# A change to a kernel

A Trainium2 kernel in raw Bass. Each change is traced through the code before it is run; then its result is given, and at the end why.

## The inputs

The reference program's inputs, by name, type and shape:

~~~text
x: float32 [4, 512, 256]
ctx_1024: float32 [4, 512, 256]
g_xattn: float32 [1]
g_ffn: float32 [1]
L0_xattn_Wq: float32 [256, 256]
L0_xattn_bq: float32 [256]
L0_xattn_Wk: float32 [256, 256]
L0_xattn_bk: float32 [256]
L0_xattn_Wv: float32 [256, 256]
L0_xattn_bv: float32 [256]
L0_xattn_Wo: float32 [256, 256]
L0_xattn_bo: float32 [256]
L0_ffn_w_router: float32 [256, 8]
L0_ffn_fc1_w: float32 [8, 256, 512]
L0_ffn_fc2_w: float32 [8, 256, 256]
L0_ffn_gate_w: float32 [256, 512]
L0_ffn_up_w: float32 [256, 512]
L0_ffn_down_w: float32 [512, 256]
~~~

## The kernel

This version passes the check below. Parts that the changes do not touch are left out, as marked.

~~~python
from contextlib import ExitStack
import concourse.bass as bass
from concourse import mybir
P = 128
ALU = mybir.AluOpType
ACT = mybir.ActivationFunctionType
AX = mybir.AxisListType
F32 = mybir.dt.float32
F32R = mybir.dt.float32r
U32 = mybir.dt.uint32
I32 = mybir.dt.int32
def flamingo_layer(nc, x, ctxT, g_xattn, g_ffn, WqT, bq, WkT, bk, WvT, bv, WoT, bo,
                   w_router, fc1_w, fc2_w, gate_w, up_w, down_w, out):
    B, S, D = x.shape
    H = 16
    DK = D // H
    T = B * S
    NT = T // P
    TB = S // P
    DC = D // P
# ... lines 21 to 25 left out
    G = 4
    NG = H // G
    GROUPS = B * NG
    TERMS = 3
    Q_PART = [0, 1, 0]
    K_PART = [0, 0, 1]
    UNIT = 2 * TERMS
    HALF = P // 2
    KS = TERMS * DK
    KM = KS + 2
    VW = 2 * DK
    VS = DK + 1
    VROW = (H - 1) * VS + VW
    UR = 32
# ... lines 40 to 44 left out
    UN = 3
    FIRST_MIXED = 2 * UN
# ... lines 47 to 52 left out
    TURNED = GROUPS - 2
# ... lines 54 to 60 left out
    with ExitStack() as stack:
        def sb(name, shape, dt=F32):
            return stack.enter_context(nc.sbuf_tensor(name, shape, dt))
        def sem(name):
            return stack.enter_context(nc.semaphore(name))
        def sems(name, n):
            return [sem(f"{name}{i}") for i in range(n)]
        ident = sb("ident", [P, P])
        before = sb("before", [P, P])
        ones = sb("ones", [P, P])
        W = {n: sb(f"w_{n}", [P, DC, D]) for n in "qkvo"}
# ... lines 72 to 99 left out
        PS = stack.enter_context(nc.psum_tensor("PS", [P, 8, 512], F32))
        fc1 = R3[:, :].rearrange("p (c e n) -> p c e n", c=DC, e=E)
        XN = R2[:, 0:2048].rearrange("p (s t d) -> p s t d", s=2, t=TB)
        XNT = R2[:, 2048:4096].rearrange("p (s c n) -> p s c n", s=2, c=DC)
        CT = R2[:, 4096:6144].rearrange("p (s c n) -> p s c n", s=2, c=DC)
        QP = R3[:, 4096:8192].rearrange("p (j a n) -> p j a n", j=4, a=2)
        QS = [QK[:, 1024 * g:1024 * (g + 1)].rearrange("p (h n) -> p h n", h=2) for g in range(NG)]
        KST = [QK[:, 4096 + 1024 * g:4096 + 1024 * (g + 1)].rearrange("p (h n) -> p h n", h=2) for g in range(NG)]
        PT = R2[:, :].rearrange("p (k h n) -> p k h n", k=TB, h=G)
        VA = R4[:, 0:NT * VROW].rearrange("p (t w) -> p t w", t=NT)
        PART = [R3[:, 2560 + 512 * n:2560 + 512 * (n + 1)] for n in range(TB - 1)]
# ... lines 111 to 116 stand in the diff
        SCALE = sb("SCALE", [P, 2, G * TB])
        SCALES = W["v"][:, :, :].rearrange("p c d -> p (c d)")
        CTX = CH[:, :, :].rearrange("p t d -> p (t d)")[:, 24:24 + TURNED // 2 * S].rearrange("p (n s) -> p n s", s=S)
        LAST = W["k"][:, :, :].rearrange("p c d -> p (c d)").rearrange("p (q w) -> p q w", q=TB)
# ... lines 121 to 123 left out
        HS = R1[:, 4096:8192].rearrange("p (s c n) -> p s c n", s=2, c=IC)
        XG = R4[:, 3072:3072 + UN * DT].rearrange("p (s d) -> p s d", s=UN)
        XGT = R4[:, 768:1536].rearrange("p (s d) -> p s d", s=UN)
        HE = R4[:, 1536:2304].rearrange("p (s d) -> p s d", s=UN)
        HET = R4[:, 2304:3072].rearrange("p (s d) -> p s d", s=UN)
# ... lines 129 to 174 left out
        w_in = {n: sem(f"w_in_{n}") for n in ("q", "k", "v", "o", "router", "shared", "fc1", "fc2", "bias", "small")}
        x_in = sems("x_in", B)
        ct_in = sems("ct_in", 2)
        const_ready, consts, units_io = sem("const_ready"), sem("consts"), sem("units_io")
        fu1_dve, fu1_act, fu2_dve, fu2_act = (sem(n) for n in ("fu1_dve", "fu1_act", "fu2_dve", "fu2_act"))
        scaled = sem("scaled")
        ln_stats, ln_mv, ln_ve, ln_rstd = sem("ln_stats"), sem("ln_mv"), sem("ln_ve"), sem("ln_rstd")
        xn_ready, xt_done, xnt_ready = sem("xn_ready"), sem("xt_done"), sem("xnt_ready")
        qk_done, v_done = sem("qk_done"), sem("v_done")
        wq_scaled = sem("wq_scaled")
        high_ready, low_ready, full_ready = sem("high_ready"), sem("low_ready"), sem("full_ready")
        qp_out = sems("qp_out", 4)
        va_ready = sem("va_ready")
        bv_ready, bvo_done, bo_scaled = sem("bv_ready"), sem("bvo_done"), sem("bo_scaled")
        va_ones = sem("va_ones")
# ... lines 190 to 196 stand in the diff
        ot_t, rden_ready, ctx_ready = sem("ot_t"), sem("rden_ready"), sem("ctx_ready")
        ctx_in, den_in, scale_out = sems("ctx_in", 2), sems("den_in", 2), sems("scale_out", 2)
        scale_ready, scale_in, ctx_scaled = sem("scale_ready"), sems("scale_in", 2), sem("ctx_scaled")
        ct_t, wo_done, x1_ready = (sem(n) for n in ("ct_t", "wo_done", "x1_ready"))
        ctt_ready, h2t_ready = sems("ctt_ready", DC), sems("h2t_ready", DC)
        wr_zero, lt_done, lt_ready = sem("wr_zero"), sem("lt_done"), sem("lt_ready")
        tg_bo_ready, x_biased = sem("tg_bo_ready"), sem("x_biased")
        h2_ready, h2_t, lg_done, lg_ready = (sem(n) for n in ("h2_ready", "h2_t", "lg_done", "lg_ready"))
        dve_route, chosen, ranked, placed = sem("dve_route"), sem("chosen"), sem("ranked"), sem("placed")
        counted, table_ready, gap_ready, exp_sc = sem("counted"), sem("table_ready"), sem("gap_ready"), sem("exp_sc")
        tokens_in, token_of, dest_ready, combined = (sem(n) for n in ("tokens_in", "token_of", "dest_ready", "combined"))
        zero_ready, zero_out, padded, scattered = sem("zero_ready"), sem("zero_out"), sem("padded"), sem("scattered")
        gu_done, silu_ready, hs_ready, down_done, base_ready = (sem(n) for n in ("gu_done", "silu_ready", "hs_ready", "down_done", "base_ready"))
        xg_in = sems("xg_in", UN)
        xg_t, xgt_ready, h1_done, se_ready, he_ready, he1 = (sem(n) for n in ("xg_t", "xgt_ready", "h1_done", "se_ready", "he_ready", "he1"))
        he_t, het_ready, y_done, y_ready = (sem(n) for n in ("he_t", "het_ready", "y_done", "y_ready"))
        y_out = sems("y_out", UN)
        ga_in = sems("ga_in", B)
        tile_ready, out_done = sem("tile_ready"), sem("out_done")
# ... lines 216 to 221 left out
        def rows_in(j):
            return sum(16 * UP if mixed(i) else 16 for i in range(j % UN, j + 1, UN))
        def table_column(j):
            return WHOLE + MIXED_AT.index(j) if mixed(j) else WHOLE_AT.index(j)
        def units(m):
# ... lines 227 to 233 stand in the diff
            qt, r = m // 2, m % 2
            return i, (h, r, qt), 2 * TB * r + TB * h + qt
        def maxima(tiles):
            return min(tiles, EARLY) + max(tiles - EARLY, 0) // 2
        TURNS = []
        for n in range(STEPS):
            TURNS += [("score", n, 0), ("score", n, 1)]
# ... lines 241 to 248 stand in the diff
        TURNS.append(("sums", STEPS - 1))
        TURN_OF = {name: turn for turn, name in enumerate(TURNS)}
        def ring_bank(*name):
            return (TURN_OF[name] + 2) % 4
        def smax_schedule(i, kt):
            s = 4 * i + EARLY // TB + kt
            return s if s < GROUPS * G else None
        BE = B - 2
        COMBINED = ((0, 0, 0, 8), (2, 2, 2, 2))
        TAIL = TB * GROUPS - 6
        WARM = 16
        USERS = [("wo", 0, 0), ("wo", 0, 1), ("wo", 1, 0), ("wo", 1, 1), ("h2_t", 0, 0), ("h2_t", 0, 1), ("wo", 2, 0),
# ... lines 261 to 264 left out
        def bank(kind, b, part=0):
            return 4 + USERS.index((kind, b, part)) % 3
# ... lines 267 to 272 left out
        def down_bank(b, t):
            return 6 + t // 2 if b < B - 1 else 4 + t
# ... lines 275 to 282 stand in the diff
            return maxima(users[-1] + 1 if users[-1] < EARLY else users[-1] + 2 - users[-1] % 2) if users else 0
        def v_bank(b, h):
            return ((0, 6), (6, 7), (6, 0))[b][h]
        def ctt(b, c):
            n = DC * b + c
            return CTX[:, n, :] if n < TURNED // 2 else CTT
# ... lines 289 to 291 left out
        def _(sp):
            sp.dma_start(CT[:, 0, :, :], ctxT[:, 0:S].rearrange("(c p) n -> p c n", p=P)).then_inc(ct_in[0], 16)
            sp.dma_start(W["k"][:, :, :], WkT.rearrange("(c p) n -> p c n", p=P)).then_inc(w_in["k"], 16)
            sp.dma_start(W["q"][:, :, :], WqT.rearrange("(c p) n -> p c n", p=P)).then_inc(w_in["q"], 16)
            sp.dma_start(CT[:, 1, :, :], ctxT[:, S:2 * S].rearrange("(c p) n -> p c n", p=P)).then_inc(ct_in[1], 16)
# ... lines 297 to 304 left out
            sp.dma_start(W["o"][:, :, :], WoT.rearrange("(c p) n -> p c n", p=P)).then_inc(w_in["o"], 16)
            def store_parts(b):
                for j in range(4):
                    dst = k_scr if j < 2 else q_scr
                    sp.wait_ge(low_ready, 4 * b + j + 1)
                    sp.dma_start(dst[b, :, (j % 2) * P:(j % 2 + 1) * P, :].rearrange("a p n -> p a n"), QP[:, j, :, :])\
                      .then_inc(qp_out[j], 16)
            def parts_stored(b):
                for j in range(4):
                    sp.wait_ge(qp_out[j], 16 * (b + 1))
            def load_group(i, pieces=range(UNIT)):
                b, g = divmod(i, NG)
                if i >= NG:
                    for r in range(2):
                        sp.wait_ge(st_done[r], G // 2 * TB * (i - NG + 1))
                else:
                    sp.wait_ge(kones, g + 1)
                rows = slice(g * G * DK, (g + 1) * G * DK)
                for piece in pieces:
                    t, r = divmod(piece, 2)
                    at = slice(HALF * r + t * DK, HALF * r + (t + 1) * DK)
                    sp.dma_start(QS[g][at, :, :].bitcast(F32),
                                 q_scr[b, Q_PART[t], rows, :].rearrange("(h r d) n -> r d h n", r=2, d=DK)[r])\
                      .then_inc(ld_group[g], 16)
                    sp.dma_start(KST[g][at, :, :].bitcast(F32),
# ... lines 330 to 336 stand in the diff
            def load_sums(i):
# ... lines 338 to 342 left out
            def load_scale(i):
                sp.wait_ge(scale_out[i % 2], times(i))
                if i == 0:
                    sp.wait_ge(v_done, 2 * B)
# ... lines 347 to 349 left out
            def load_expert(e):
                e = slice(e, e + 1)
# ... lines 352 to 357 left out
            EXPERTS_AT = {GROUPS - NG: (0,), GROUPS - 2: (1, 2)}
            store_parts(0)
            parts_stored(0)
            load_group(0)
            store_parts(1)
            load_group(1)
            store_parts(2)
            load_group(2)
            load_max(0)
# ... lines 367 to 386 stand in the diff
                    sp.wait_ge(wr_zero, 1)
                    sp.dma_start(wr[:, :, 0:E], w_router.rearrange("(c p) n -> p c n", p=P)).then_inc(w_in["router"], 16)
                if i == 4:
                    parts_stored(B - 1)
                for e in EXPERTS_AT.get(i, ()):
                    load_expert(e)
                if i == GROUPS - 1:
# ... lines 394 to 396 left out
            load_scale(TURNED - 1)
            for e in range(3, E):
                if e == 5:
                    sp.wait_ge(summed, (TB - 1) * GROUPS)
# ... lines 401 to 455 left out
        def _(pool):
# ... lines 457 to 483 left out
            def rstd_first(b):
                pool.wait_ge(ln_ve, b + 1)
                sl = slice(b * TB, (b + 1) * TB)
# ... lines 487 to 489 left out
            for g in range(NG):
# ... lines 491 to 493 left out
            rstd_first(3)
# ... lines 495 to 505 stand in the diff
                nc.gpsimd.tensor_scalar(bv_wide[:, c, :], ones[:, :], bv_col[:, c:c + 1], None, ALU.mult).then_inc(bv_ready, 1)
# ... lines 507 to 510 left out
            def rest_of_parts(b, j):
                pool.wait_ge(full_ready, 4 * (b - 2) + j + 1)
                pool.wait_ge(low_ready, 4 * b + j)
                nc.gpsimd.tensor_tensor(QP[:, j, 1, :], QP[:, j, 1, :], QP[:, j, 0, :], ALU.subtract).then_inc(low_ready, 1)
            def rstd_second(b):
                pool.wait_ge(ln_ve, B + b + 1)
                sl = slice(b * TB, (b + 1) * TB)
# ... lines 518 to 521 left out
            def scale_context(n):
                for h in range(2):
                    pool.wait_ge(ctx_in[h], 16 * G * (n + 1))
                    pool.wait_ge(scale_in[h], 16 * (n + 1))
                nc.gpsimd.tensor_tensor(CTX[:, n, :], CTX[:, n, :], SCALES, ALU.mult).then_inc(ctx_scaled, 1)
# ... lines 527 to 543 left out
            nc.gpsimd.iota(unit_io[:, 1, :], [[UR, UP * MIXED]], base=0, channel_multiplier=0,
                           allow_small_or_imprecise_dtypes=True).then_inc(units_io, 1)
# ... lines 546 to 561 stand in the diff
                    at = G * DK * (i % 2) + DK * j
                    pool.dma_start(CTX[at:at + DK, i // 2, :], OT[i % 2][P // G * j:P // G * j + DK, :]).then_inc(ctx_in[i % 2], 16)
            def add_part(i, kt):
# ... lines 565 to 581 stand in the diff
            scale_context(TURNED // 2 - 2)
            rstd_second(1)
            add_part(TURNED + 1, 1)
            scale_context(TURNED // 2 - 1)
            add_part(TURNED + 1, 2)
            add_part(TURNED + 1, 3)
# ... lines 588 to 601 left out
        def _(act):
            act.dma_start(W["v"][:, :, :], WvT.rearrange("(c p) n -> p c n", p=P)).then_inc(w_in["v"], 16)
# ... lines 604 to 606 left out
            def v_copy(b, at_bank, h):
                act.wait_ge(v_done, 2 * b + h + 1)
                at = slice(b * TB + 2 * h, b * TB + 2 * h + 2)
                nc.scalar.copy(VA[:, at, 0:H * VS].rearrange("p t (h w) -> p t h w", w=VS)[:, :, :, 0:DK],
                               at_bank.rearrange("p (t h w) -> p t h w", t=2, w=DK)).then_inc(va_ready, 1)
# ... lines 612 to 619 left out
            for c in range(DC):
                nc.scalar.activation(W["q"][:, c, :], W["q"][:, c, :], ACT.Copy, scale=0.25).then_inc(wq_scaled, 1)
            def xnt_copy(b):
                if b >= 2:
                    act.wait_ge(qk_done, 4 * (b - 1))
                for c in range(DC):
                    act.wait_ge(xt_done, 2 * b + c + 1)
                    nc.scalar.copy(XNT[:, b % 2, c, :], PS[:, c, :]).then_inc(xnt_ready, 1)
            def bias_of(j):
                return bias_sc[:, 1 - j // 2, j % 2:j % 2 + 1]
            def first_part(b, j):
# ... lines 631 to 633 left out
                nc.scalar.activation(QP[:, j, 0, :].bitcast(F32R), PS[:, qk_bank(b, j), :], ACT.Identity, bias=bias_of(j),
                                     scale=1.0).then_inc(high_ready, 1)
# ... lines 636 to 646 stand in the diff
            for b in range(B):
                if b == 2:
                    for h in range(2):
                        v_copy(b, PS[:, v_bank(b, h), :], h)
# ... lines 651 to 656 left out
                if b == 0:
                    xnt_copy(0)
                    v_copy(1, PS[:, v_bank(1, 0), :], 0)
# ... lines 660 to 667 stand in the diff
                if b == 0:
                    v_copy(1, PS[:, v_bank(1, 1), :], 1)
            def sums_copy(n):
                i, kt = divmod(n, TB)
                act.wait_ge(pv_done, n + 1)
                if kt == 0 and 2 <= i < TURNED + 2:
# ... lines 674 to 677 left out
                nc.scalar.copy(PART[kt - 1] if kt else OT[i % 2], PS[:, ring_bank("sums", n), :]).then_inc(sums_out, 1)
            def h2t_first(b):
                act.wait_ge(h2_t, 2 * b + 1)
                nc.scalar.copy(H2T[:, 0, b * S:(b + 1) * S], PS[:, bank("h2_t", b, 0), :]).then_inc(h2t_ready[0], 1)
            for i in range(GROUPS):
                for kt in range(TB):
                    for j in range(G):
                        act.wait_ge(st_done[j % 2], G // 2 * (TB * i + kt) + j // 2 + 1)
                        if i:
# ... lines 687 to 700 stand in the diff
            def silu(b, c):
                n = IC * b + c
# ... lines 703 to 719 left out
            nc.scalar.copy(XGT[:, 0, :], PS[:, 0, 0:D]).then_inc(xgt_ready, 1)
            def hidden_copy(j, u):
                act.wait_ge(he_t, j + 1)
                nc.scalar.copy(HET[:, u, :], PS[:, 4, 0:IE]).then_inc(het_ready, 1)
# ... lines 724 to 739 left out
            for j in range(SLOTS):
# ... lines 741 to 749 left out
                m, at = divmod(j - (FIRST_MIXED - UN), UN)
# ... lines 751 to 760 left out
        def _(dve):
# ... lines 762 to 776 left out
            def one_max(n):
                i, _, at = max_tile(n)
                dve.wait_ge(smax_done[n % 2], n // 2 + 1)
                nc.vector.tensor_reduce(nmax[:, i % 2, at:at + 1], PS[:, smax_bank(n), :], AX.X,
                                        ALU.max, negate=True).then_inc(max_ready, 1)
            early = iter(range(EARLY))
            def early_max(count):
                for _ in range(count):
                    one_max(next(early))
            def two_max(n):
                i, _, at = max_tile(n)
                for r in range(2):
# ... lines 789 to 794 stand in the diff
                                               scalar=bias_sc[:, 1 - j // 2, j % 2:j % 2 + 1], in1=QP[:, j, 0, :],
                                               op0=ALU.add, op1=ALU.subtract).then_inc(low_ready, 1)
# ... lines 797 to 815 left out
            statistics_x(3)
            rest(1, 1)
# ... lines 818 to 826 stand in the diff
                    dve.wait_ge(scale_out[i % 2], times(i - 2))
                nc.vector.reciprocal(SCALE[:, i % 2, :], DENS[:, i % 2, :]).then_inc(scale_ready, 1)
            def denominators(i):
                dve.wait_ge(ot_t, i - TURNED + 1)
                if i >= TURNED + 2:
                    dve.wait_ge(ctx_ready, i - TURNED - 1)
                o = PS[:, 7, :].rearrange("p (q h w) -> p q h w", q=TB, h=G)
                nc.vector.reciprocal(rden[:, i % 2, :, :], o[:, :, :, DK]).then_inc(rden_ready, 1)
            def head_out(i):
                dve.wait_ge(rden_ready, i - TURNED + 1)
                o = PS[:, 7, :].rearrange("p (q h w) -> p q h w", q=TB, h=G)
                nc.vector.tensor_tensor(
                    LAST[:, :, (i - TURNED) * G * DK:(i - TURNED + 1) * G * DK].rearrange("p q (h w) -> p q h w", h=G),
                    o[:, :, :, 0:DK], rden[:, i % 2, :, :].unsqueeze(3).to_broadcast([P, TB, G, DK]),
                    ALU.mult).then_inc(ctx_ready, 1)
            def bias_row():
                dve.wait_ge(bo_scaled, 1)
                dve.wait_ge(bvo_done, 1)
                nc.vector.scalar_tensor_tensor(out=tg_bo[:, :], in0=PS[:, 3, 0:D], scalar=tg[:, 0:1], in1=tg_bo[:, :],
                                               op0=ALU.mult, op1=ALU.add).then_inc(tg_bo_ready, 1)
# ... lines 847 to 984 left out
            def tail(n):
# ... lines 986 to 1002 left out
                if n == 5:
                    place(0)
# ... lines 1005 to 1012 stand in the diff
                    t = smax_schedule(i, kt)
# ... lines 1014 to 1020 stand in the diff
                        if kt == 1 and h == 1 and i > TURNED:
                            head_out(i - 1)
                    tail(TB * i + kt - TAIL)
            logits_turned(1)
            denominators(GROUPS - 1)
            head_out(GROUPS - 1)
# ... lines 1027 to 1094 left out
            for j in range(SLOTS):
# ... lines 1096 to 1107 left out
                m, at = divmod(j - (FIRST_MIXED - UN), UN)
# ... lines 1109 to 1138 left out
        def _(pe):
            mm = nc.tensor.matmul
# ... lines 1141 to 1144 left out
            def rows_transpose(b):
                for c in range(DC):
                    pe.wait_ge(xn_ready, TB * (b + 1))
                    if b:
                        pe.wait_ge(xnt_ready, 2 * b)
                    pe.wait_ge(va_ready, 2 * b if b == B - 1 else 1)
                    for t in range(TB):
                        last = nc.tensor.transpose(PS[:, c, t * P:(t + 1) * P], XN[:, b % 2, t, c * P:(c + 1) * P], ident[:, :])
                    last.then_inc(xt_done, 1)
            def scores_for_max(n):
                i, (h, r, qt), _ = max_tile(n)
                b, g = divmod(i, NG)
                if n % (G * TB) == 0:
                    pe.wait_ge(ld_group[g], 16 * 2 * UNIT * (b + 1))
                at = slice(HALF * r, HALF * r + KS)
                if n == 0:
# ... lines 1161 to 1167 stand in the diff
                   start=True, stop=True).then_inc(smax_done[n % 2], 1)
            def turn_free(*name):
                if TURN_OF[name] < 4:
                    return
# ... lines 1172 to 1191 stand in the diff
                    scores_for_max(next(early))
            def value_rows(b, h, tiles=(0, 1)):
# ... lines 1194 to 1197 left out
                if b == 2 and h == 1:
                    pe.wait_ge(xnt_ready, 2 * b + 1)
                for t in (2 * h + n for n in tiles):
                    for c in range(DC):
                        last = mm(PS[:, v_bank(b, h), (t % 2) * D:(t % 2 + 1) * D], CT[:, b % 2, c, t * P:(t + 1) * P],
                                  W["v"][:, c, :], start=(c == 0), stop=(c == DC - 1))
                    if t % 2:
                        last.then_inc(v_done, 1)
            def chunk(b, j):
                if j == 2:
# ... lines 1208 to 1213 stand in the diff
                if j < 2:
                    pe.wait_ge(w_in["k"], 16)
                else:
                    pe.wait_ge(wq_scaled, DC)
                w, src = (W["k"], CT) if j < 2 else (W["q"], XNT)
                for c in range(DC):
# ... lines 1220 to 1227 stand in the diff
                pe.wait_ge(w_in["o"], 16)
                pe.wait_ge(full_ready, 6)
                for c in range(DC):
                    last = mm(PS[:, 3, 0:D], bv_wide[:, c, :], W["o"][:, c, :], start=(c == 0), stop=(c == DC - 1))
                last.then_inc(bvo_done, 1)
# ... lines 1233 to 1243 left out
            for b in range(1, B):
# ... lines 1245 to 1250 left out
                    rows_transpose(b + 1)
                chunk(b, 2)
# ... lines 1253 to 1267 stand in the diff
                pe.wait_ge(exp_done, G * (n + 1))
                turn_free("sums", n)
                if n == 0:
                    pe.wait_ge(va_ready, 2 * (B - 1))
                if n == TB * NG * (B - 1):
                    pe.wait_ge(va_ready, 2 * B)
                for j in range(G):
                    last = mm(PS[32 * j:32 * j + VW, ring_bank("sums", n), :], VA[:, b * TB + kt, (g * G + j) * VS:(g * G + j) * VS + VW], PT[:, kt, j, :],
                              start=True, stop=True, tile_position=(0, 32 * j))
                last.then_inc(pv_done, 1)
            def out_transpose(i):
                pe.wait_ge(summed, (TB - 1) * (i + 1))
                pe.wait_ge(max_ready, maxima(G * TB * GROUPS))
                wait(pe, ctx_ready, i - TURNED)
                for qt in range(TB):
                    last = nc.tensor.transpose(PS[:, 7, qt * P:(qt + 1) * P], OT[i % 2][:, qt * P:(qt + 1) * P], ident[:, :])
                last.then_inc(ot_t, 1)
            def bank_free(kind, b, part=0):
                n = USERS.index((kind, b, part))
                if n < 3:
                    pe.wait_ge(max_ready, maxima(G * TB * GROUPS))
                    return
                kind, b, part = USERS[n - 3]
# ... lines 1291 to 1300 left out
            def last_transpose():
                pe.wait_ge(ctx_ready, GROUPS - TURNED)
                bank_free("ctx_t", B - 1, 1)
                for t in range(TB):
                    last = nc.tensor.transpose(PS[:, bank("ctx_t", B - 1, 1), t * P:(t + 1) * P], LAST[:, t, :], ident[:, :])
                last.then_inc(ct_t, 1)
            def out_projection(b, halves=(0, 1)):
# ... lines 1308 to 1311 left out
                for h in halves:
                    bank_free("wo", b, h)
                    for t in range(2):
                        for c in range(DC):
                            last = mm(PS[:, bank("wo", b, h), t * D:(t + 1) * D],
# ... lines 1317 to 1319 left out
            def h2_transpose(b):
                pe.wait_ge(h2_ready, TB * (b + 1))
                for c in range(DC):
                    bank_free("h2_t", b, c)
                    for t in range(TB):
                        last = nc.tensor.transpose(PS[:, bank("h2_t", b, c), t * P:(t + 1) * P],
                                                   CH[:, b * TB + t, c * P:(c + 1) * P], ident[:, :])
                    last.then_inc(h2_t, 1)
            def router(b):
# ... lines 1329 to 1332 left out
                for t in range(TB):
                    for c in range(DC):
                        last = mm(PS[32 * t:32 * (t + 1), bank("router", b), 0:P], wr[:, c, :],
# ... lines 1336 to 1338 left out
            def router_rows(b):
                pe.wait_ge(lt_ready, b + 1)
                nc.tensor.transpose(PS[:, bank("router", b), P:2 * P], LT[:, b % 2, :], ident[:, :]).then_inc(lg_done, 1)
            def rank(b):
                sl = slice(b * TB, (b + 1) * TB)
                at = PS[:, bank("rank", b), 0:TB * E]
# ... lines 1345 to 1347 left out
                mm(at, ones[:, :], PRE[:, sl, :].rearrange("p t e -> p (t e)"), start=False, stop=True).then_inc(ranked, 1)
            def tail(n):
# ... lines 1350 to 1362 left out
                    h2_transpose(1)
# ... lines 1364 to 1370 stand in the diff
                pe.wait_ge(m_in[i % 2], 32 * (i // 2 + 1))
                if i < NG:
                    pe.wait_ge(kones, g + 1)
                def scores(kt, j):
# ... lines 1375 to 1377 left out
                    if n == 2:
                        pe.wait_ge(full_ready, 8)
                    turn_free("score", TB * i + kt, j)
                    h, r = divmod(j, 2)
                    at = slice(HALF * r, HALF * r + KM)
                    mm(PS[:, ring_bank("score", TB * i + kt, j), :], KST[g][at, h, kt * P:(kt + 1) * P], QS[g][at, h, :],
                       start=True, stop=True).then_inc(st_done[r], 1)
                for kt in range(TB):
# ... lines 1386 to 1389 left out
                    scores(kt, 1)
# ... lines 1391 to 1402 stand in the diff
                    elif i:
                        values(i - 1, TB - 1)
                    if kt == 1 and i > TURNED:
                        out_transpose(i - 1)
                    tail(TB * i + kt - TAIL)
            values(GROUPS - 1, TB - 1)
            def gate_or_up(b, c, k):
                n = IC * b + c
                if k == 0:
# ... lines 1412 to 1418 stand in the diff
                        for d in range(DC):
# ... lines 1420 to 1423 left out
                for d in range(DC):
                    last = mm(PS[:, gu_bank(n, k), :], w[:, d, c * P:(c + 1) * P], H2T[:, d, b * S:(b + 1) * S],
                              start=(d == 0), stop=(d == DC - 1))
                if k == 1:
                    last.then_inc(gu_done, 1)
# ... lines 1429 to 1431 left out
            def down_part(b, c, t):
# ... lines 1433 to 1435 left out
                last = mm(PS[:, down_bank(b, t), half * D:(half + 1) * D], HS[:, b % 2, c, t * P:(t + 1) * P],
                          wdown[:, c, :], start=(c == 0 and half == 0), stop=(c == IC - 1), skip_group_check=True)
                if c == IC - 1 and (t % 2 or b == B - 1):
                    last.then_inc(down_done, 1)
# ... lines 1440 to 1492 left out
            def transpose_rows(j):
# ... lines 1494 to 1496 left out
                for c in range(DC):
                    last = nc.tensor.transpose(PS[:, 0, c * P:(c + 1) * P], XG[:, u, c * P:(c + 1) * P], ident[:, :])
                last.then_inc(xg_t, 1)
            def transpose_hidden(j):
# ... lines 1501 to 1503 left out
                for c in range(IE // P):
                    last = nc.tensor.transpose(PS[:, 4, c * P:(c + 1) * P], HE[:, u, c * P:(c + 1) * P], ident[:, :])
                last.then_inc(he_t, 1)
            def first_product(j):
# ... lines 1508 to 1510 left out
                if mixed(j):
# ... lines 1512 to 1514 left out
                    for c in range(DC):
                        for g in range(UP):
                            last = mm(PS[UR * g:UR * (g + 1), 1 + u, :], XGT[:, u, c * P + UR * g:c * P + UR * (g + 1)],
                                      FU1[:, g, c, :], start=(c == 0), stop=(c == DC - 1), tile_position=(0, UR * g))
                else:
                    e = expert_of(expert1[u])
                    for c in range(DC):
                        last = mm(PS[:, 1 + u, :], XGT[:, u, c * P:(c + 1) * P], fc1[:, c, e, :],
                                  start=(c == 0), stop=(c == DC - 1))
                last.then_inc(h1_done, 1)
            def second_product(j):
# ... lines 1526 to 1528 left out
                if mixed(j):
# ... lines 1530 to 1532 left out
                    for c in range(IE // P):
                        for g in range(UP):
                            last = mm(PS[UR * g:UR * (g + 1), 5 + u, 0:D], HET[:, u, c * P + UR * g:c * P + UR * (g + 1)],
                                      FU2[:, g, c, :], start=(c == 0), stop=(c == IE // P - 1), tile_position=(0, UR * g))
                else:
                    e = expert_of(expert2[u])
                    for c in range(IE // P):
                        last = mm(PS[:, 5 + u, 0:D], HET[:, u, c * P:(c + 1) * P], fc2[:, c, e, :],
# ... lines 1541 to 1580 left out
def kernel(**inputs):
# ... lines 1582 to 1585 left out
    B, S, D = a['x'].shape
# ... lines 1587 to 1597 left out
    for name, v in zip(_INS, laid):
        v = _np.ascontiguousarray(v)
        arrays[f"in_{name}_dram"] = v
        args.append(nc.dram_tensor(f"in_{name}_dram", v.shape, mybir.dt.from_np(v.dtype), kind="ExternalInput").ap())
    args.append(nc.dram_tensor("out_dram", (B, S, D), F32, kind="ExternalOutput").ap())
# ... lines 1603 to 1605 left out
~~~

## The check

Each version is built for the chip and then run in the instruction-level simulator with its race detector on. The run must end, and the outputs must be finite and agree with the reference within bounds. A version can fail by a data race, a semaphore race, a deadlock, NaN or inf, wrong values, a read of memory that it has not written, or a refusal by the build. The simulator fills memory that was never written with NaN and refuses most reads of bytes that still belong to an earlier tile.

## Change 1, to the kernel above

~~~diff
--- before.py
+++ after.py
@@ -111,6 +111,7 @@
         OT = [R4[:, NT * VROW + 512 * i:NT * VROW + 512 * (i + 1)] for i in range(2)]
         nmax = sb("nmax", [P, 2, G * TB])
         nmax_parts = sb("nmax_parts", [P, 2, 2, G * TB])
+        mturned = sb("mturned", [P, 2, 2 * G * TB])
         mparts = sb("mparts", [2 * G * TB, 2, P])
         rden = sb("rden", [P, 2, TB, G])
         DENS = sb("DENS", [P, 2, G * TB])
@@ -190,7 +191,7 @@
         ld_group = sems("ld_group", NG)
         kones = sem("kones")
         smax_done, max_ready = sems("smax_done", 2), sem("max_ready")
-        high_max, split_ready, mt_done, m_ready = sem("high_max"), sem("split_ready"), sem("mt_done"), sem("m_ready")
+        high_max, split_ready, turned_max, m_ready = sem("high_max"), sem("split_ready"), sem("turned_max"), sem("m_ready")
         m_in = sems("m_in", 2)
         summed = sem("summed")
         st_done, exp_done, pv_done, sums_out = sems("st_done", 2), sem("exp_done"), sem("pv_done"), sem("sums_out")
@@ -227,7 +228,7 @@
             return range(UP * m, UP * (m + 1))
         STEPS = GROUPS * TB
         EARLY = 7 * G
-        EARLY_J = ((0, 0, 0, 0), (0, 0, 0, 0), (2, 2, 2, 2), (4, 4, 4, 4))
+        EARLY_J = ((0, 0, 0, 0), (0, 0, 0, 0), (2, 2, 4, 4), (4, 4, 4, 4))
         def max_tile(n):
             i, m = divmod(n, G * TB)
             h, m = divmod(m, 2 * TB)
@@ -241,8 +242,6 @@
             if n < 2:
                 TURNS.append(("v", n))
             TURNS.append(("score", n, 2))
-            if n % TB == 2 and n // TB + 1 < GROUPS:
-                TURNS.append(("max", n // TB + 1))
             TURNS.append(("score", n, 3))
             if n:
                 TURNS.append(("sums", n - 1))
@@ -275,8 +274,10 @@
         def qk_bank(b, j):
             return 2 + j if b < B - 1 or j < 2 else j - 2
         def smax_bank(n):
-            if n < 2 * TB:
+            if n < TB:
                 return (7, 6)[n % 2]
+            if n < 3 * TB:
+                return (7, 6, 0, 1)[n % 4]
             return (7, 6, 4, 5)[n % 4] if n < EARLY else 4 + (n - EARLY + 2) % 4
         def max_user(n):
             users = [m for m in range(n) if smax_bank(m) == smax_bank(n)]
@@ -330,7 +331,7 @@
                                  k_scr[b, K_PART[t], rows, :].rearrange("(h r d) n -> r d h n", r=2, d=DK)[r])\
                       .then_inc(ld_group[g], 16)
             def load_max(i):
-                sp.wait_ge(m_ready, i + 1)
+                sp.wait_ge(m_ready, TB * (i + 1))
                 for part in range(2):
                     sp.dma_start(QS[i % NG][KS + part:P:HALF, :, :].bitcast(F32).rearrange("p h n -> p (h n)"),
                                  mparts[G * TB * part:G * TB * (part + 1), i % 2, :]).then_inc(m_in[i % 2], 16)
@@ -367,20 +368,18 @@
             load_group(3)
             store_parts(3)
             for i in range(GROUPS):
-                if i and (i + 3) % NG == 0 and i + 3 < GROUPS:
-                    parts_stored((i + 3) // NG)
-                if 0 < i and i + 3 < GROUPS:
-                    load_group(i + 3, range(0, UNIT - 2))
                 if i + 1 < GROUPS:
                     load_max(i + 1)
-                if 0 < i and i + 3 < GROUPS:
-                    load_group(i + 3, range(UNIT - 2, UNIT))
                 if 0 <= i - 1 < TURNED:
                     load_sums(i - 1)
                 if 0 <= i - 2 < TURNED:
                     store_scale(i - 2)
                 if 0 <= i - 3 < TURNED:
                     load_scale(i - 3)
+                if i and (i + 3) % NG == 0 and i + 3 < GROUPS:
+                    parts_stored((i + 3) // NG)
+                if 0 < i and i + 3 < GROUPS:
+                    load_group(i + 3)
                 if i == GROUPS - NG + 1:
                     for t_, src in ((wgate, gate_w), (wup, up_w), (wdown, down_w)):
                         sp.dma_start(t_[:, :, :], src.rearrange("(c p) n -> p c n", p=P)).then_inc(w_in["shared"], 16)
@@ -495,11 +494,19 @@
             def split_max(i):
                 pool.wait_ge(max_ready, maxima(G * TB * (i + 1)))
                 if i >= 2:
-                    pool.wait_ge(mt_done, i - 1)
+                    pool.wait_ge(turned_max, i - 1)
                 nc.gpsimd.tensor_copy(nmax_parts[:, i % 2, 0, :].bitcast(F32R), nmax[:, i % 2, :]).then_inc(high_max, 1)
                 pool.wait_ge(high_max, i + 1)
                 nc.gpsimd.tensor_tensor(nmax_parts[:, i % 2, 1, :], nmax[:, i % 2, :], nmax_parts[:, i % 2, 0, :],
                                         ALU.subtract).then_inc(split_ready, 1)
+            def max_rows(i):
+                pool.wait_ge(turned_max, i + 1)
+                if i >= 2:
+                    pool.wait_ge(m_in[i % 2], 32 * (i // 2))
+                for k in range(TB):
+                    at = slice(32 * k, 32 * (k + 1))
+                    nc.gpsimd.tensor_copy(mparts[:, i % 2, at], mturned[at, i % 2, :]).then_inc(m_ready, 1)
+                pool.wait_ge(m_ready, TB * (i + 1))
             pool.wait_ge(kones, NG)
             pool.wait_ge(w_in["small"], 64)
             for c in range(DC):
@@ -546,16 +553,17 @@
             pool.wait_ge(units_io, 4 + UP)
             for b in (2, 3):
                 for j in range(4):
-                    if b == 3 and j == 2:
+                    if b == 3 and j == 1:
                         split_max(0)
                     rest_of_parts(b, j)
+                    if b == 3 and j == 1:
+                        pool.wait_ge(low_ready, 4 * b + j + 1)
+                        max_rows(0)
             pool.wait_ge(xn_ready, NT)
             pool.wait_ge(tg_bo_ready, 1)
             def bias_x(tiles):
                 for t in tiles:
                     nc.gpsimd.tensor_tensor(X[:, t, :], X[:, t, :], tg_bo[:, :], ALU.add).then_inc(x_biased, 1)
-            bias_x(range(4))
-            split_max(1)
             def pack_out(i):
                 pool.wait_ge(summed, (TB - 1) * (i + 1))
                 for j in range(G):
@@ -565,17 +573,20 @@
                 pool.wait_ge(sums_out, TB * i + kt + 1)
                 pool.wait_ge(summed, (TB - 1) * i + kt - 1)
                 nc.gpsimd.tensor_tensor(OT[i % 2], OT[i % 2], PART[kt - 1], ALU.add).then_inc(summed, 1)
-            for i in range(TURNED):
-                add_part(i, 1)
-                add_part(i, 2)
-                if i >= 4 and i % 2 == 0:
-                    scale_context((i - 4) // 2)
-                split_max(i + 2)
-                add_part(i, 3)
-                pack_out(i)
+            bias_x(range(4))
+            for i in range(TURNED + 1):
+                split_max(i + 1)
+                max_rows(i + 1)
+                if i:
+                    add_part(i - 1, 3)
+                    pack_out(i - 1)
                 if i < 6:
                     bias_x(range(4 + 2 * i, 6 + 2 * i))
-            add_part(TURNED, 1)
+                add_part(i, 1)
+                if i >= 5 and i % 2:
+                    scale_context((i - 5) // 2)
+                if i < TURNED:
+                    add_part(i, 2)
             rstd_second(0)
             add_part(TURNED, 2)
             add_part(TURNED, 3)
@@ -636,11 +647,6 @@
                 if b >= 2:
                     nc.scalar.activation(QP[:, j, 1, :], PS[:, qk_bank(b, j), :], ACT.Identity, bias=bias_of(j),
                                          scale=1.0).then_inc(full_ready, 1)
-            def max_rows(i):
-                act.wait_ge(mt_done, i + 1)
-                if i >= 2:
-                    act.wait_ge(m_in[i % 2], 32 * (i // 2))
-                nc.scalar.copy(mparts[:, i % 2, :], PS[0:2 * G * TB, ring_bank("max", i) if i else 2, 0:P]).then_inc(m_ready, 1)
             def load_context(b):
                 act.wait_ge(v_done, 2 * (b - 1))
                 act.dma_start(CT[:, b % 2, :, :], ctxT[:, b * S:(b + 1) * S].rearrange("(c p) n -> p c n", p=P)).then_inc(ct_in[b % 2], 16)
@@ -660,8 +666,6 @@
                 if 0 < b < B - 1:
                     xnt_copy(b + 1)
                 first_part(b, 2)
-                if b == B - 1:
-                    max_rows(0)
                 first_part(b, 3)
                 if b == 0:
                     xnt_copy(1)
@@ -687,14 +691,12 @@
                             act.wait_ge(pv_done, TB * (i - 1) + kt + 1)
                         if i == 0 and kt == 2 and j == 2:
                             act.wait_ge(v_done, 2 * B)
-                        if i == 0 and kt < 2 and j == 2:
-                            v_copy(B - 1, PS[:, ring_bank("v", kt), :], kt)
                         nc.scalar.activation(PT[:, kt, j, :], PS[:, ring_bank("score", TB * i + kt, j), :], ACT.Exp).then_inc(exp_done, 1)
                         n = TB * i + kt - TAIL
                         if j == 3 and n in (2, 4):
                             h2t_first(n // 2 - 1)
-                        if j == 2 and kt == 2 and i + 1 < GROUPS:
-                            max_rows(i + 1)
+                    if i == 0 and kt < 2:
+                        v_copy(B - 1, PS[:, ring_bank("v", kt), :], kt)
                     if TB * i + kt:
                         sums_copy(TB * i + kt - 1)
             sums_copy(STEPS - 1)
@@ -789,6 +791,11 @@
                     dve.wait_ge(smax_done[r], n // 2 + 1)
                 nc.vector.tensor_reduce(nmax[:, i % 2, at:G * TB:G * TB // 2], PS[:, smax_bank(n):smax_bank(n) + 2, :], AX.X,
                                         ALU.max, negate=True).then_inc(max_ready, 1)
+            def turn_max(i):
+                dve.wait_ge(split_ready, i + 1)
+                if i >= 2:
+                    dve.wait_ge(m_ready, TB * (i - 1))
+                nc.vector.transpose(mturned[:, i % 2, :], nmax_parts[:, i % 2, :, :].rearrange("p a n -> p (a n)")).then_inc(turned_max, 1)
             def rest(b, j):
                 dve.wait_ge(high_ready, 4 * b + j + 1)
                 nc.vector.scalar_tensor_tensor(out=QP[:, j, 1, :], in0=PS[:, qk_bank(b, j), :],
@@ -818,9 +825,6 @@
             rest(1, 2)
             rest(1, 3)
             normalise_x(3)
-            for b in (2, 3):
-                for j in range(4):
-                    early_max(EARLY_J[b][j])
             def scale_of(i):
                 dve.wait_ge(den_in[i % 2], times(i))
                 if i >= 2:
@@ -1005,8 +1009,13 @@
                     statistics(2)
             def normalised(b):
                 normalise(b, B, lambda t: CH[:, b * TB + t, 0:D], h2_ready)
-            bias_row()
-            early_max(EARLY - sum(map(sum, EARLY_J)))
+            for b in (2, 3):
+                for j in range(4):
+                    if b == B - 1 and j == 3:
+                        bias_row()
+                    early_max(EARLY_J[b][j])
+                    if b == B - 1 and j == 1:
+                        turn_max(0)
             dve.wait_ge(consts, 9)
             for i in range(GROUPS):
                 for kt in range(TB):
@@ -1014,7 +1023,9 @@
                     for h in range(2):
                         if t is not None:
                             two_max(TB * t + 2 * h)
-                        if kt == 1 and h == 0 and 0 <= i - 2 < TURNED:
+                        if kt == 1 and h == 0 and i + 1 < GROUPS:
+                            turn_max(i + 1)
+                        if kt == 2 and h == 0 and 0 <= i - 2 < TURNED:
                             scale_of(i - 2)
                         if kt == 1 and h == 0 and i > TURNED:
                             denominators(i - 1)
@@ -1161,7 +1172,9 @@
                     pe.wait_ge(va_ready, 4)
                 if n == 1:
                     pe.wait_ge(va_ready, 5)
-                if n == 10:
+                if n == 6:
+                    pe.wait_ge(xnt_ready, 2 * B)
+                if n == 14:
                     pe.wait_ge(full_ready, 4)
                 wait(pe, max_ready, max_user(n))
                 mm(PS[:, smax_bank(n), :], QS[g][at, h, qt * P:(qt + 1) * P], KST[g][at, h, :],
@@ -1172,20 +1185,10 @@
                 kind, n, *j = TURNS[TURN_OF[name] - 4]
                 if kind == "score":
                     pe.wait_ge(exp_done, G * n + j[0] + 1)
-                if kind == "max":
-                    pe.wait_ge(m_ready, n + 1)
                 if kind == "v":
                     pe.wait_ge(va_ready, 2 * (B - 1) + n + 1)
                 if kind == "sums":
                     pe.wait_ge(sums_out, n + 1)
-            def max_transpose(i):
-                pe.wait_ge(split_ready, i + 1)
-                if i == 0:
-                    pe.wait_ge(full_ready, 5)
-                if i:
-                    turn_free("max", i)
-                nc.tensor.transpose(PS[0:2 * G * TB, ring_bank("max", i) if i else 2, 0:P],
-                                    nmax_parts[:, i % 2, :, :].rearrange("p a n -> p (a n)"), ident[:, :]).then_inc(mt_done, 1)
             early = iter(range(EARLY))
             def early_scores(count):
                 for _ in range(count):
@@ -1208,6 +1211,8 @@
                     pe.wait_ge(xnt_ready, 2 * (b + 1))
                 if b == 1 or b == 2:
                     pe.wait_ge(low_ready, 4 * (b - 1) + j + 1)
+                if b == B - 1 and j >= 2:
+                    pe.wait_ge(max_ready, 3 * TB)
                 if b == B - 1:
                     pe.wait_ge(full_ready, j + 1)
                     pe.wait_ge(ct_in[b % 2], 16 * (b // 2 + 1))
@@ -1220,8 +1225,6 @@
                     last = mm(PS[:, qk_bank(b, j), :], w[:, c, (j % 2) * P:(j % 2 + 1) * P], src[:, b % 2, c, :],
                               start=(c == 0), stop=(c == DC - 1))
                 last.then_inc(qk_done, 1)
-                if b == B - 1 and j == 2:
-                    max_transpose(0)
                 early_scores(EARLY_J[b][j])
             def bias_product():
                 pe.wait_ge(bv_ready, DC)
@@ -1253,15 +1256,17 @@
                 if b == B - 1:
                     bias_product()
                 chunk(b, 3)
-            def last_value_rows(h):
-                turn_free("v", h)
-                if h == 0:
+            def last_value_rows(h, n):
+                if n == 0:
+                    turn_free("v", h)
+                if n == 0 and h == 0:
                     pe.wait_ge(full_ready, 7)
-                for t in (2 * h, 2 * h + 1):
-                    for c in range(DC):
-                        last = mm(PS[:, ring_bank("v", h), (t % 2) * D:(t % 2 + 1) * D], CT[:, (B - 1) % 2, c, t * P:(t + 1) * P],
-                                  W["v"][:, c, :], start=(c == 0), stop=(c == DC - 1))
-                last.then_inc(v_done, 1)
+                t = 2 * h + n
+                for c in range(DC):
+                    last = mm(PS[:, ring_bank("v", h), n * D:(n + 1) * D], CT[:, (B - 1) % 2, c, t * P:(t + 1) * P],
+                              W["v"][:, c, :], start=(c == 0), stop=(c == DC - 1))
+                if n:
+                    last.then_inc(v_done, 1)
             def values(i, kt):
                 b, g = divmod(i, NG)
                 n = TB * i + kt
@@ -1364,7 +1369,6 @@
                 if n == 5:
                     rank(0)
                     router(1)
-            early_scores(EARLY - sum(map(sum, EARLY_J)))
             pe.wait_ge(consts, 9)
             for i in range(GROUPS):
                 b, g = divmod(i, NG)
@@ -1391,12 +1395,12 @@
                     mx[0]()
                     mx[1]()
                     if i == 0 and kt < 2:
-                        last_value_rows(kt)
+                        last_value_rows(kt, 0)
                     scores(kt, 2)
-                    if kt == 2 and i + 1 < GROUPS:
-                        max_transpose(i + 1)
                     mx[2]()
                     mx[3]()
+                    if i == 0 and kt < 2:
+                        last_value_rows(kt, 1)
                     scores(kt, 3)
                     if kt:
                         values(i, kt - 1)
@@ -1412,7 +1416,6 @@
                     if n == 0:
                         pe.wait_ge(w_in["shared"], 48)
                         pe.wait_ge(exp_done, G * TB * GROUPS)
-                        pe.wait_ge(sums_out, STEPS - 1)
                     if n == 1:
                         pe.wait_ge(sums_out, STEPS)
                     if c == 0:
~~~

### Trace

1. Hunks in order.
   - `mturned` added, [128, 2, 32] F32.
   - `mt_done` becomes `turned_max`.
   - `EARLY_J` reshaped; `("max", …)` turns dropped from `TURNS`.
   - `smax_bank` gives banks 0 and 1 to n = 6, 7, 10, 11.
   - `load_max` waits `TB * (i + 1)`; on SP, `load_group` moves behind the scale loads.
   - Pool: `max_rows` added, and its loop reordered.
   - ACT: `max_rows` removed, the last `v_copy` calls moved.
   - DVE: `turn_max` added, early maxima moved, `scale_of` moved to kt 2.
   - PE: waits moved to n = 6 and n = 14, `max_transpose` removed, `max_ready` wait added in `chunk`, last value rows split in halves, one `sums_out` wait removed.

2. Shapes. With S = 512 and D = 256: TB = 4, DC = 2, G = 4, NG = 4, B = 4, GROUPS = 16, TURNED = 14, STEPS = 64, EARLY = 28. The new `EARLY_J` sums to 12 + 16 = 28, so dropping the remainder calls on PE and DVE leaves no tile unissued. `mturned` costs 256 bytes per partition, which is small.

3. Does the DVE transpose give what the PE transpose gave? The input is [128, 32]. The Trainium skill's VectorE page says the DVE transpose works in independent 32×32 blocks. So `mturned[32k+r, c]` = parts[32k+c, r]. `mparts[:, i % 2, at], mturned[at, i % 2, :]` with at = 32k..32k+31 gives mparts[r, 32k+c] = parts[32k+c, r], the full transpose. Rows 0–15 are the high part and 16–31 the low part, as `load_max` slices them. All operands lie in SBUF, so Pool may touch them; starts are 0/32/64/96.

4. Buffer reuse in the new chain. nmax_parts: `split_max(i)` waits `turned_max` ≥ i−1, so transpose i−2 is done. mturned: `turn_max(i)` waits `m_ready` ≥ 4(i−1), so all four copies of i−2 are done. mparts: `max_rows(i)` waits `m_in[i%2]` ≥ 32(i//2), the load of i−2. For i = 2 these are 1, 4 and 32; for i = 15, 14, 56 and 224. nmax: group i+2 is first written at DVE step (i, kt 1), since smax_schedule is 4i+7+kt. `turn_max(i)` had waited `split_ready` ≥ i+1 in the previous i. Each ordering is closed.

5. Banks 0 and 1 for early tiles. n = 6 follows `chunk(2, 2)`; `rows_transpose(3)` was issued just before it and itself waits `va_ready` 6, which covers v_bank(2,1) = 0. The wait `xnt_ready` ≥ 8 covers ACT's reads of banks 0 and 1. ACT runs `xnt_copy(3)` before `first_part(2, 2)`, so no cycle arises. n = 10 waits max_ready 7 through `max_user`. `chunk(3, 2)` and `chunk(3, 3)` write banks 0 and 1 after `max_ready` ≥ 12, past n = 11. Banks 4 and 5 begin at n = 14 and 15, with full_ready 4 meaning all of b = 2 is read. n = 28..31 take banks 6, 7, 4, 5 with users 25, 24, 26, 27. No open access is found.

6. Can group 0's chain deadlock during setup? Pool's `split_max(0)` needs max_ready 16, that is n = 12..15 after `chunk(3, 0)`. `turn_max(0)` sits on DVE after n = 19, after `chunk(3, 1)`. n = 16 needs ld_group[1], which SP issues before `store_parts(2)`. Pool's `rest_of_parts(3, 1)` needs full_ready 6; ACT's earlier QP stores on SP precede `load_max(0)`. Then `max_rows(0)` gives m_ready 4. `load_max(0)` holds `load_group(3)` and `store_parts(3)`, which none of these need. `bias_row` on DVE follows n = 23, while PE issues `bias_product` after n = 23. It closes.

7. The ring without max. Turns: s00 0, s01 1, v0 2, s02 3, s03 4, s10 5, s11 6, v1 7, s12 8, s13 9, sums0 10, s20 11. v0 has bank 0, s02 bank 1, s03 bank 2. Splitting v0 around s02 leaves bank 0 to v0 until turn 6, which waits va_ready 7. ACT copies v0 after exp s03; s03 waits only exp s00. s20 waits va_ready 8, copied after the exps of kt 1 and before `sums_copy(0)`. The second half's start flag clears written-bits only, not the first half's finished data. CT slot 1 is overwritten by PT[2, 2], still behind `v_done` 2·B. No cycle.

8. The removed `sums_out` wait. There are now 64·5 + 2 = 322 turns. sums63 is turn 321, bank 3; sums62 is turn 320, bank 2; the last scores 2 and 3 are in banks 0 and 1. Before, 337 turns put sums63 in bank 2 and sums62 in bank 1. The definition of `gu_bank` is left out; the old pair of waits fits n = 0 in banks 0–1 and n = 1 in banks 2–3. Then n = 0 needs only `exp_done` and n = 1 keeps `sums_out` 64.

9. Steady state, i = 5 as the middle trip. Pool: `split_max(6)` needs tiles finished at DVE (5, 0); `max_rows(6)` needs DVE (5, 1); then `add_part(4, 3)`, pack, `add_part(5, 1)` needs ACT (5, 2), `scale_context(0)`, `add_part(5, 2)`. scale_context(0) needs the scale of group 1, loaded in SP trip 4 after DVE (3, 2) and SP trip 3. SP trip 5 may wait for ctx_scaled before `load_group(8)`, first needed at PE (6, 1); `load_max(6)` was issued at the top of that trip. Nothing Pool waits for lies behind SP's block.

10. Late `load_group`: it waits st_done 8(i−NG+1) and comes two trips before `load_max` of the same slot, so rows are not overwritten out of order. ld_group guards the first max tile. parts_stored still precedes it.

11. Tail. Pool i = 14: `split_max(15)`, `max_rows(15)`, `add_part(13, 3)`, `pack_out(13)`, `add_part(14, 1)`; then `rstd_second(0)` and `add_part(14, 2)` as before. Contexts 0..4 fall on i = 5, 7, 9, 11, 13. `scale_of(13)` now follows `denominators(14)` at i = 15; the latter depends on summed 45, not on scale 13. bias_x still covers 16 tiles.

12. Does removing ACT's `max_rows` drop an implied ordering? It formerly implied through split_max(i+1) that add_part(i−1, 1) and (i−1, 2) were done before `sums_copy` refilled PART. It never covered add_part(i−1, 3) before sums(i, 3), so an explicit `summed` wait must exist for PART[2]; the lines inside `sums_copy` that would hold it are left out. Similarly the bank 3 guard between `bias_row` and s01 sits in left-out lines, and the old transpose used bank 2 and did not provide it.

13. Weighing. No certain fault appears. The riskiest new access is the PE write of tiles 6 and 7 into banks 0 and 1, closed by `pe.wait_ge(xnt_ready, 2 * B)` and, on the other side, `pe.wait_ge(max_ready, 3 * TB)`. The remaining risk is a PART race if the unseen wait covers only part of the tiles. The forecast is a pass.

Verdict before the run: it passes the check (chance of passing: 77 in 100).

### Result

The version passed the check. It also gave the right result on a Trainium2 chip.

## Why change 1 passed

A near version failed with a data race:

~~~text
RaceCondition: Serialization hazard (Pool instruction with Q7 core 2 reading SBUF partitions 32-47 then Pool instruction with Q7 core 0 reading SBUF partitions 32-47): the earlier instruction is Pool instruction #49 and engine Pool is only synchronized with Pool instructions through #48 when the current instruction issues; two Q7 cores both reading, or both writing, the same 16 SBUF partitions at the same time can corrupt data and hang the Pool engine (seen on trn2 hardware). Make the Pool engine wait for the earlier instruction's completion before it issues the current one.
Earlier instruction:
[cut]
~~~

From that version to this one:

~~~diff
--- before.py
+++ after.py
@@ -507,4 +507,5 @@
                     at = slice(32 * k, 32 * (k + 1))
                     nc.gpsimd.tensor_copy(mparts[:, i % 2, at], mturned[at, i % 2, :]).then_inc(m_ready, 1)
+                pool.wait_ge(m_ready, TB * (i + 1))
             pool.wait_ge(kones, NG)
             pool.wait_ge(w_in["small"], 64)
@@ -557,4 +558,5 @@
                     rest_of_parts(b, j)
                     if b == 3 and j == 1:
+                        pool.wait_ge(low_ready, 4 * b + j + 1)
                         max_rows(0)
             pool.wait_ge(xn_ready, NT)
~~~

The place most likely to break is Pool's new `max_rows`, whose copies read `mturned[at, i % 2, :]` at starts 0, 32, 64 and 96. Cores are counted from an operand's start, so core 0 reads partitions 32-47 in the k = 1 copy, while core 2 reads them in a full-height instruction. The message states the rule: two cores must not both read, or both write, the same 16 partitions at once, so Pool must wait for the earlier instruction. The Trainium skill's GPSIMD page agrees that consecutive Pool instructions are no barrier between cores.

The message's order, core 2 then core 0, is likely `rest_of_parts(3, 1)` (#49) followed by the k = 1 copy of `max_rows(0)`. `pool.wait_ge(low_ready, 4 * b + j + 1)` waits for 14: 8 increments from `rest` on the Vector engine and 6 from `rest_of_parts`, so that subtract is finished.

In the loop no such wait is needed. `turned_max` follows `split_ready`, which comes from the Pool instruction just before.

The reverse order, copies then `rest_of_parts(3, 2)`, `bias_x` or `add_part`, is held by `pool.wait_ge(m_ready, TB * (i + 1))`. A version lacking only that wait was not run.

The trace in hindsight. The forecast was right, but no step decided the main risk. Step 3 checked the copies' memory and starts and never asked which Q7 core serves each start; neither new self-wait on Pool was examined. Its chosen riskiest access, tiles 6 and 7 in banks 0 and 1, is closed as step 5 says.

Step 1 lists the wait at n = 6 as moved, but `pe.wait_ge(xnt_ready, 2 * B)` there is new; only the `full_ready` wait moved, from n = 10 to n = 14. The recounted turns (322, `sums` 63 in bank 3), early tiles (12 + 16 = 28) and `max_ready` limits agree with the code.

Step 8 guessed `gu_bank`, step 9 a `ctx_scaled` wait, and step 12 rested on left-out lines of `sums_copy`. The pass settles those doubts for the simulator; the chip run gave right results.

To carry over. When partition-offset copies on GPSIMD are placed among full-height GPSIMD instructions, check on both sides that a completion wait separates any two that give the same 16 partitions to different cores, counting cores from each operand's start.
